# A change to a kernel

A Trainium2 kernel in raw Bass. Each change is traced through the code before it is run; then its result is given, and at the end why.

## The inputs

The reference program's inputs, by name, type and shape:

~~~text
x: float32 [16, 56, 128]
ctx_1024: float32 [16, 1500, 128]
L0_attn_Wqk_t: float32 [128, 128]
L0_attn_Wv_t: float32 [128, 128]
L0_attn_Wo_t: float32 [128, 128]
L0_attn_tau_t: float32 [16, 1, 1]
L0_attn_Wqk_c: float32 [128, 128]
L0_attn_Wv_c: float32 [128, 128]
L0_attn_Wo_c: float32 [128, 128]
L0_attn_tau_c: float32 [8, 1, 1]
L0_attn_ln1_w: float32 [128]
L0_attn_ln1_b: float32 [128]
L0_attn_ln2_w: float32 [128]
L0_attn_ln2_b: float32 [128]
L0_attn_gamma1: float32 [128]
L0_attn_gamma2: float32 [128]
L0_xattn_wq: float32 [128, 128]
L0_xattn_bq: float32 [128]
L0_xattn_wk: float32 [128, 128]
L0_xattn_bk: float32 [128]
L0_xattn_wv: float32 [128, 128]
L0_xattn_bv: float32 [128]
L0_xattn_wo: float32 [128, 128]
L0_xattn_bo: float32 [128]
L0_ffn_gate_w: float32 [8, 128]
L0_ffn_wg: float32 [8, 512, 128]
L0_ffn_wu: float32 [8, 512, 128]
L0_ffn_wd: float32 [8, 128, 512]
~~~

## The kernel

This version passes the check below. Parts that the changes do not touch are left out, as marked.

~~~python
from contextlib import ExitStack
import numpy as np
import concourse.bass as bass
from concourse import mybir
F32 = mybir.dt.float32
F32R = mybir.dt.float32r
ALU = mybir.AluOpType
ACT = mybir.ActivationFunctionType
AX = mybir.AxisListType
B, N, D, S = 16, 56, 128, 1500
H, DH = 16, 8
CH, CD = 8, 16
E, I = 8, 512
EPS = 1e-5
PAIRS = B // 2
PITCH = 64
HQ = H * N
HALF = HQ // 2
# ... lines 19 to 21 left out
QT7 = HQ // 128
IT = I // 128
TT = B * N // 128
GH = 4
GROUPS = H // GH
SHIFT_ROW = 3 * GH * DH
# ... lines 28 to 33 left out
        self.engine, self.sem, self.n = engine, sem, 0
# ... lines 35 to 40 left out
        self.engine = engine
        return self
def shape_constants():
    row = np.arange(128)
    ident = np.eye(128)
    head = (row[:, None] // DH == np.arange(H)[None, :]) * 1.0
    den = (row[:, None] == 32 * (row[None, :] // 32) + 16) * 1.0
    quarter = (row[:, None] // DH % 4 == np.arange(4)[None, :]) * 1.0
    block = np.where(row[:, None] // CD == row[None, :] // CD, 0.0, OFF_BLOCK)
    before = np.broadcast_to((np.arange(E)[None, :] < np.arange(E)[:, None]) * 1.0, (128, E, E)).reshape(128, -1)
    parts = {"ident": ident, "den": den, "block": block,
             "ones": np.ones((128, 128)), "head": head, "quarter": quarter, "before": before}
# ... lines 53 to 57 left out
    return np.concatenate(lots, axis=1), at
def build(nc, x_in, ctx_in, mats_in, rows_in, cols_in, gate_in, consts_in, const_at, wgu_in, wd_in, out):
    ctx = ExitStack()
    with ctx:
# ... lines 62 to 65 left out
        PS = ctx.enter_context(nc.psum_tensor("PS", [128, 8, 512], F32))
        X = sb("X", [128, PAIRS, D])
# ... lines 68 to 75 left out
        C = {n: consts[:, a:a + w] for n, (a, w) in const_at.items()}
# ... lines 77 to 81 left out
        Tb = T[:, :].rearrange("p (b n) -> p b n", n=PITCH)
# ... lines 83 to 90 left out
        def layernorm(dve, step, number, src, dst, ready):
# ... lines 92 to 99 left out
            for p in range(PAIRS):
                last = nc.vector.tensor_scalar(dst[:, p, :], src[:, p, :], moments[:, p, 0:1], rstd[:, p:p + 1],
                                               ALU.subtract, ALU.mult)
# ... lines 103 to 116 left out
        def exists(n, count):
            return not isinstance(n, int) or n < count
        def later(n, first):
            return not isinstance(n, int) or n >= first
# ... lines 121 to 125 left out
        values = sb("values", [KR, 2, KT, H // 2, 32])
# ... lines 127 to 135 left out
        STACK_DMAS = 3 * GROUPS
# ... lines 137 to 140 left out
        def load_ctx(sp, b, j):
            sp.dma_start(ctxT[:, j, :], ctx_in[bass.ds(b, 1), :, :].rearrange("a p k -> p (a k)")
                         ).then_inc(ctx_loaded[j], 16)
        def project_keys(pe, b, j, u, c, bank=MISC):
# ... lines 145 to 148 left out
        def project_values(pe, b, j, u, c, bank=MISC):
# ... lines 150 to 161 left out
        def read_keys(act, b, j, u, c, bank=MISC):
            if later(b, 1):
                act.wait_ge(k_lo_ready, KC * (b - 1) + c + 1)
            act.wait_ge(k_projected, KC * b + c + 1)
            k = slice(KW * c, KW * c + KW)
            if c == 0 and later(b, 2):
# ... lines 168 to 171 left out
        def split_keys(pool, b, j, u):
            if later(b, 2):
                pool.wait_ge(stack_loaded[j], 16 * STACK_DMAS * u)
            for c in range(KC):
                pool.wait_ge(k_ready, KC * b + c + 1)
                k = slice(KW * c, KW * c + KW)
                nc.gpsimd.tensor_tensor(k_lo[:, j, k], k_full[:, k], k_hi[:, j, k].bitcast(F32), ALU.subtract
                                        ).then_inc(k_lo_ready, 1)
        def read_values(dve, b, j, c, bank=MISC):
            dve.wait_ge(v_projected, KC * b + c + 1)
            if c == 0 and later(b, 2):
                dve.wait_ge(pv_done, KT * (b - 1))
            nc.vector.tensor_tensor(
                values[:, j, 4 * c:4 * c + 4, :, 0:2 * DH],
# ... lines 186 to 191 stand in the diff
        with s1:
            Z = sb1("Z", [128, PAIRS, D])
            Y = sb1("Y", [128, PAIRS, D])
            qkT = sb1("qkT", [128, PAIRS * 128])
            v_all = sb1("v_all", [N, B, D])
            coef = sb1("coef", [128, 3])
            scaled = sb1("scaled", [128, PAIRS * 128])
# ... lines 199 to 206 stand in the diff
            probsT = sb1("probsT", [N, 2, H, 128])
            heads_out = sb1("heads_out", [128, 2, 2, 4 * PITCH])
            wo_quarter = sb1("wo_quarter", [128, 4, D])
            wo_scaled = sb1("wo_scaled", [128, 2, D])
            gram_left = sb1("gram_left", [128, B, D])
            gram_right = sb1("gram_right", [128, B, D])
            gram = sb1("gram", [128, B, D])
            gmin = sb1("gmin", [128, B])
            gsum = sb1("gsum", [128, B])
# ... lines 216 to 226 left out
            qk_copied = sem("qk_copied")
            v_copied = sem("v_copied")
            blocks_dve = sem("blocks_dve")
            blocks_pool = sem("blocks_pool")
            logits_done = sem("logits_done")
            max_done = sem("max_done")
            shifted_ready = sem("shifted_ready")
# ... lines 234 to 253 left out
            mixed = sem("mixed")
            mixed_copied = sem("mixed_copied")
            outc_done = sem("outc_done")
            x1_ready = sem("x1_ready")
            HEADS = PS[:, 6, :]
# ... lines 259 to 270 stand in the diff
                    sp.dma_start(X[:, :, :], x_in).then_inc(x_loaded, 16)
                    sp.dma_start(consts[:, :], consts_in).then_inc(consts_loaded, 16)
                    sp.dma_start(cols[:, :], cols_in).then_inc(consts_loaded, 16)
                    sp.dma_start(rows[:, :, :], rows_in).then_inc(consts_loaded, 16)
                    sp.dma_start(mats[:, :, :], mats_in).then_inc(weights_loaded, 16)
# ... lines 276 to 279 left out
                def _(pool):
                    nc.gpsimd.memset(minus_half[:, :], -0.5).then_inc(eps_added, 1)
                    layernorm_power(pool, 0)
                    layernorm_power(pool, 1)
                    pool.wait_ge(consts_loaded, 48)
                    pool.wait_ge(scaled_ready, 1)
# ... lines 286 to 297 stand in the diff
                    def turn(p, j, u):
                        if exists(p + 3, PAIRS):
                            blocks(p + 3, 1 - j)
                    pipelined(pool, turn, PAIRS)
# ... lines 302 to 307 left out
                def _(act):
# ... lines 309 to 317 left out
                    def copy_qk(p, j):
                        if later(p, 2):
                            act.wait_ge(logits_done, p - 1)
                        nc.scalar.copy(qk_pair[:, j, :], qkT[:, bass.ts(p, 128)]).then_inc(qk_copied, 1)
                    def copy_v(p, j):
                        nc.scalar.copy(v_pair[:, j, :, :], v_all[:, bass.ts(p, 2), :]).then_inc(v_copied, 1)
                    def exp(p, j):
                        act.wait_ge(shifted_ready, p + 1)
                        nc.scalar.activation(probs[:, j, :], probs[:, j, :], ACT.Exp).then_inc(exp_ready, 1)
# ... lines 327 to 330 left out
                        nc.scalar.copy(v_all[:, 4 * c:4 * c + 4, :],
                                       PS[0:N, 4 + c, :].rearrange("p (b d) -> p b d", b=4)).then_inc(v_all_ready, 1)
                    act.wait_ge(v_all_ready, 4)
                    copy_v(0, 0)
# ... lines 335 to 340 stand in the diff
                            for c in range(2):
                                act.wait_ge(turned, 4 * p + 2 * a + c + 1)
                                h0 = 8 * a + 4 * c
# ... lines 344 to 351 stand in the diff
                        if exists(p + 2, PAIRS):
                            copy_v(p + 2, j)
                    pipelined(act, turn, PAIRS)
                    for c in range(KC):
                        read_keys(act, 0, 0, 0, c)
                    for c in range(2):
                        act.wait_ge(y_turned, c + 3)
                        once = PS[:, c, :].rearrange("p (b n) -> p b n", n=PITCH).unsqueeze(2)
                        nc.scalar.activation(T2[:, 8 * c:8 * c + 8, :, :], once.broadcast_to([128, B // 2, 2, PITCH]),
                                             ACT.Identity, bias=COL["ln2_b"], scale=COL["ln2_w"]).then_inc(y_copied, 1)
                    for c in range(4):
                        act.wait_ge(qkc_projected, c + 1)
                        r = slice(PITCH, 2 * PITCH)
# ... lines 365 to 382 left out
                def _(dve):
# ... lines 384 to 386 left out
                    layernorm(dve, step, 0, X, Z, z_ready)
# ... lines 388 to 390 left out
                    nc.vector.tensor_scalar(coef[:, 0:1], COL["tau_t"], 2.0 / DH ** 0.5, None, ALU.mult)
                    nc.vector.tensor_scalar(coef[:, 1:2], COL["tau_t"], -1.0 / DH ** 0.5, None, ALU.mult)
                    nc.vector.tensor_scalar(coef[:, 2:3], COL["tau_c"], -2.0 / N ** 0.5, None, ALU.mult
                                            ).then_inc(coef_ready, 1)
                    dve.wait_ge(coef_ready, 1)
                    dve.wait_ge(qk_read, 2)
                    nc.vector.tensor_scalar(scaled[:, :], qkT[:, :], coef[:, 0:1], None, ALU.mult)
# ... lines 398 to 425 stand in the diff
                        nc.vector.tensor_reduce(out=row_sum[:, j, :], in_=tile, axis=AX.X, op=ALU.add).then_inc(sum_done, 1)
                        dve.wait_ge(sum_done, p + 1)
                        nc.vector.reciprocal(row_sum[:, j, :], row_sum[:, j, :]).then_inc(inverse_done, 1)
                        dve.wait_ge(inverse_done, p + 1)
# ... lines 430 to 437 stand in the diff
                            step.mark(nc.vector.tensor_tensor(wo_scaled[:, 1, :], MAT["Wo_c"], ROW["gamma2"], ALU.mult))
                            step.wait()
                            for k in range(4):
                                last = nc.vector.tensor_scalar(wo_quarter[:, k, :], wo_scaled[:, 0, :],
                                                               C["quarter"][:, k:k + 1], None, ALU.mult)
# ... lines 443 to 461 stand in the diff
                    layernorm(dve, step, 2, Z, Y, y_ready)
                    step.mark(nc.vector.tensor_tensor(X[:, :, :], X[:, :, :], Z[:, :, :], ALU.add))
                    dve.wait_ge(left_filled, 1)
                    step.mark(nc.vector.memset(gram_left[PITCH // 2:PITCH, :, :], 0.0))
                    step.wait()
                    for c in range(4):
                        dve.wait_ge(qkc_projected, c + 1)
                        for side, r in ((gram_right, PITCH), (gram_left, N)):
# ... lines 470 to 472 left out
                    mask = C["block"].unsqueeze(1).broadcast_to([128, 8, D])
                    for c in range(2):
                        part = gram[:, 8 * c:8 * c + 8, :]
                        dve.wait_ge(gram_done, c + 1)
                        step.mark(nc.vector.scalar_tensor_tensor(
                            part, PS[:, 2 * c:2 * c + 2, :].rearrange("p a (b d) -> p (a b) d", b=4), coef[:, 2:3], mask,
                            ALU.mult, ALU.add))
                        step.wait()
                        nc.vector.tensor_reduce(out=gmin[:, 8 * c:8 * c + 8], in_=part, axis=AX.X, op=ALU.min
                                                ).then_inc(gram_shift, 1)
                    for c in range(2):
# ... lines 484 to 487 left out
                        nc.vector.tensor_tensor(part, part, total.unsqueeze(2).broadcast_to([128, 8, D]), ALU.mult
# ... lines 489 to 492 left out
                    for c in range(2):
                        dve.wait_ge(outc_done, c + 1)
                        nc.vector.tensor_tensor(X[:, 4 * c:4 * c + 4, :], X[:, 4 * c:4 * c + 4, :],
# ... lines 496 to 500 left out
                def _(pe):
                    def turn_tokens(number):
                        for c in range(2):
                            pe.wait_ge(y_ready, 2 * number + c + 1)
                            for p in range(4):
                                last = nc.tensor.transpose(PS[:, c, 128 * p:128 * p + 128], Y[:, 4 * c + p, :], C["ident"])
# ... lines 507 to 511 left out
                        pe.wait_ge(y_copied, c + 1)
                        nc.tensor.matmul(PS[:, 2 + c, :], MAT["Wqk_t"], T[:, c * 512:(c + 1) * 512], start=True, stop=True
                                         ).then_inc(qk_projected, 1)
                    for b in range(B):
                        mm = nc.tensor.matmul(PS[0:N, 4 + b // 4, 128 * (b % 4):128 * (b % 4) + 128], Tb[:, b, 0:N],
# ... lines 517 to 540 stand in the diff
                                                       probs[:, j, (8 * a + h) * N:(8 * a + h + 1) * N], C["ident"])
                            if h % 4 == 3:
                                last.then_inc(turned, 1)
                    def attend(p, j):
                        pe.wait_ge(v_all_ready, 4)
                        pe.wait_ge(v_copied, p + 1)
                        pe.wait_ge(turned_copied[1], p + 1)
                        for e in range(2):
                            for k in range(4):
                                last = nc.tensor.matmul(
                                    PS[32 * k:32 * k + 32, 6, 256 * e:256 * e + 256], v_pair[:, j, e, 32 * k:32 * k + 32],
                                    probsT[:, j, 4 * k:4 * k + 4, PITCH * e:PITCH * e + PITCH], start=True, stop=True)
                        last.then_inc(pv1_done, 1)
                    def project_heads(p, j):
                        pe.wait_ge(pv1_copied, p + 1)
                        if later(p, 1):
                            pe.wait_ge(out1_added, p)
                        if not isinstance(p, int) or p + 1 < PAIRS:
                            pe.wait_ge(probs_ready, p + 2)
                        for k in range(4):
                            for e in range(2):
                                last = nc.tensor.matmul(PS[PITCH * e:PITCH * e + PITCH, 7, 0:D],
                                                        heads_out[:, j, e, PITCH * k:PITCH * k + PITCH], wo_quarter[:, k, :],
# ... lines 564 to 572 stand in the diff
                    def turn(p, j, u):
                        if later(p, 1):
# ... lines 575 to 590 stand in the diff
                    first_keys(pe, 0)
                    turn_tokens(1)
                    pe.wait_ge(y_copied, 4)
                    for b in range(B):
                        twice = T2[:, b, :, :].rearrange("p a n -> p (a n)")
# ... lines 596 to 600 left out
                    for c in range(2):
                        nc.tensor.matmul(PS[:, 6 + c, :], MAT["Wv_c"], T2[:, 8 * c:8 * c + 8, 0, :], start=True, stop=True
                                         ).then_inc(vc_projected, 1)
                    for b in range(B):
# ... lines 605 to 607 left out
                        r = slice(0, PITCH + N)
# ... lines 609 to 623 left out
                    for c in range(2):
                        for p in range(4 * c, 4 * c + 4):
                            for e in range(2):
                                last = nc.tensor.matmul(
                                    PS[PITCH * e:PITCH * e + PITCH, 4 + c, 128 * (p % 4):128 * (p % 4) + 128],
                                    qkT[:, 128 * p + PITCH * e:128 * p + PITCH * e + PITCH], gram[:, 2 * p + e, :],
# ... lines 630 to 637 left out
        def load_gate_up(sp, e, j):
            sp.dma_start(w_gate_up[:, j, :], wgu_in[bass.ds(e, 1), :, :].rearrange("a p n -> p (a n)")
                         ).then_inc(gate_up_loaded[j], 16)
        def load_down(sp, e, j):
            sp.dma_start(w_down[:, j, :, :], wd_in[bass.ds(e, 1), :, :, :].rearrange("a p t n -> p (a t) n")
# ... lines 643 to 646 left out
        with s2:
# ... lines 648 to 653 left out
            HALF_TILES = [slice(0, -(-HALF // 128)), slice(-(-HALF // 128), QT7)]
# ... lines 655 to 683 left out
            def max_bank(b, n):
                return BANK_OF["max", n] if later(b, 1) else (n + 4) % 6
            def turn_bank(b, a):
                return bank("turn", a) if later(b, 1) else MISC
            q_all = sb2("q_all", [128, B * PITCH])
            Y2 = q_all[:, :].rearrange("p (a d) -> p a d", a=PAIRS)
            q_hi = sb2("q_hi", [128, B * PITCH], F32R)
            k_stack = sb2("k_stack", [SHIFT_ROW + 1, 2, GROUPS, S], F32R)
            q_block_hi = sb2("q_block_hi", [128, 2, HQ], F32R)
            q_copies = sb2("q_copies", [SHIFT_ROW, GROUPS, B, N], F32R)
            q_stack = sb2("q_stack", [128, 2, HQ], F32R)
            chunk_max = sb2("chunk_max", [128, QT7, KC])
            P = sb2("P", [KR, RING, HQ])
# ... lines 697 to 726 left out
            with nc.Block() as block:
                @block.sync
                def _(sp):
                    def load_stack(b, j):
# ... lines 731 to 734 left out
                        for q, part in enumerate((k_hi, k_lo, k_hi)):
                            for g in range(GROUPS):
                                sp.dma_start(k_stack[32 * q:32 * q + 32, j, g, :].bitcast(F32),
                                             part[32 * g:32 * g + 32, j, :].bitcast(F32)).then_inc(stack_loaded[j], 16)
                    def load_copies():
                        sp.wait_ge(q_split, 2)
                        for q, part in enumerate((q_hi[:, :].bitcast(F32), q_hi[:, :].bitcast(F32), q_all[:, :])):
                            for g in range(GROUPS):
                                sp.dma_start(q_copies[32 * q:32 * q + 32, g, :, :].bitcast(F32),
                                             part[32 * g:32 * g + 32].rearrange("p (b n) -> p b n", n=PITCH)
# ... lines 745 to 752 left out
                    for j in range(2):
                        for g in range(GROUPS):
# ... lines 755 to 761 left out
                    def period(b, j, u):
                        if exists(b + 1, B):
                            load_stack(b + 1, 1 - j)
                            load_shift(b + 1, 1 - j, 0)
                        if exists(b + 3, B):
                            sp.wait_ge(v_projected, KC * (b + 2))
                            load_ctx(sp, b + 3, 1 - j)
                        if exists(b + 1, B):
# ... lines 770 to 775 left out
                def _(pool):
# ... lines 777 to 779 left out
                    def blocks(b, j):
                        q = q_hi[:, :].bitcast(F32).rearrange("p (b n) -> p b n", n=PITCH)[:, bass.ds(b, 1), 0:N]
                        nc.gpsimd.tensor_tensor(q_block_hi[:, j, :].rearrange("p (h n) -> p h n", h=H),
                                                q.broadcast_to([128, H, N]),
                                                C["head"].unsqueeze(2).broadcast_to([128, H, N]), ALU.mult
                                                ).then_inc(q_blocks, 1)
                    def stack_queries(b, j):
                        lay = [SHIFT_ROW, GROUPS, GH, N]
                        own = C["quarter"][0:SHIFT_ROW, :].unsqueeze(1).unsqueeze(3).broadcast_to(lay)
                        nc.gpsimd.tensor_tensor(
                            q_stack[0:SHIFT_ROW, j, :].rearrange("p (g h n) -> p g h n", g=GROUPS, h=GH),
                            q_copies[:, :, bass.ds(b, 1), :].bitcast(F32).broadcast_to(lay), own, ALU.mult
                            ).then_inc(q_stacked, 1)
                    pool.wait_ge(q_split, 1)
                    blocks(0, 0)
                    blocks(1, 1)
                    pool.wait_ge(copies_loaded, 16 * STACK_DMAS)
                    stack_queries(0, 0)
                    def period(b, j, u):
                        if exists(b + 1, B):
                            if later(b, 1):
                                pool.wait_ge(s_done, KT * b)
                            stack_queries(b + 1, 1 - j)
                        if exists(b + 2, B):
                            pool.wait_ge(max_scored, QT7 * KC * (b + 1))
                            blocks(b + 2, j)
# ... lines 806 to 808 left out
                def _(act):
# ... lines 810 to 814 left out
                    def negate_rows(b, j, u, a):
                        if a == 0 and later(b, 2):
                            act.wait_ge(shift_loaded[j], 16 * QT7 * u)
                        act.wait_ge(max_turned, 2 * b + a + 1)
                        r = slice(0, HALF_TILES[a].stop - HALF_TILES[a].start)
                        nc.scalar.mul(neg_rows[r, j, a, :], turn_bank(b, a)[r, 0:128], -1.0).then_inc(rows_ready, 1)
                    def exps(b, t):
                        act.wait_ge(s_done, KT * b + t + 1)
                        if later(b, 1) or t >= RING:
                            act.wait_ge(pv_done, KT * b + t - RING + 1)
                        nc.scalar.activation(P[:, t % RING, :].rearrange("p (a n) -> p a n", a=2),
                                             PS[0:KR, 2 * (t % 2):2 * (t % 2) + 2, 0:HALF], ACT.Exp).then_inc(p_ready, 1)
# ... lines 827 to 832 left out
                    def period(b, j, u):
                        for t in range(KT):
                            exps(b, t)
                            if exists(b + 2, B) and t in KEY_SLOTS:
                                c = KEY_SLOTS.index(t)
                                read_keys(act, b + 2, j, u + 1, c, bank("key", c))
                            if exists(b + 1, B) and t in TURN_SLOTS:
                                negate_rows(b + 1, 1 - j, u if j == 0 else u + 1, TURN_SLOTS.index(t))
                            if t == SUMS_SLOT and later(b, 1):
# ... lines 842 to 845 left out
                def _(dve):
                    step = steps_of["dve"].again(dve)
                    layernorm(dve, step, 3, X, Y2, y2_ready)
                    dve.wait_ge(y2_ready, 2)
                    nc.vector.tensor_tensor(X[:, :, :], X[:, :, :], ROW["bo"].unsqueeze(1).broadcast_to([128, PAIRS, D]),
                                            ALU.add).then_inc(o_scaled, 1)
                    projected = PS[:, 2:4, :].rearrange("p a n -> p (a n)")
                    for c, part in enumerate((slice(0, 2 * PITCH), slice(2 * PITCH, B * PITCH))):
                        dve.wait_ge(q_projected, c + 1)
                        step.mark(nc.vector.tensor_scalar(q_all[:, part], projected[:, part], COL["bq"], DH ** -0.5,
                                                          ALU.add, ALU.mult))
# ... lines 857 to 859 left out
                        nc.vector.tensor_tensor(q_all[:, part], q_all[:, part], q_hi[:, part].bitcast(F32), ALU.subtract
                                                ).then_inc(q_split, 1)
                    def take_max(b, j, n):
                        dve.wait_ge(max_scored, QT7 * KC * b + n + 1)
                        nc.vector.tensor_reduce(out=chunk_max[:, n // KC, n % KC:n % KC + 1],
                                                in_=PS[:, max_bank(b, n), 0:KW], axis=AX.X, op=ALU.max
                                                ).then_inc(max_taken, 1)
                    def join_max(b, a):
                        tiles = HALF_TILES[a]
                        dve.wait_ge(max_taken, QT7 * KC * b + tiles.stop * KC)
                        if later(b, 1):
                            dve.wait_ge(max_turned, 2 * b)
                        nc.vector.tensor_reduce(out=max_turn[:, a, 0:tiles.stop - tiles.start], in_=chunk_max[:, tiles, :],
                                                axis=AX.X, op=ALU.max).then_inc(max_ready, 1)
# ... lines 874 to 879 left out
                    def invert(b, a):
                        half = slice(2 * N * a, 2 * N * a + 2 * N)
                        dve.wait_ge(den_done, b + 1)
                        nc.vector.reciprocal(heads_out2[:, half], DEN[:, half]).then_inc(den_inverted, 1)
                    def scale_heads(b):
                        dve.wait_ge(den_inverted, 2 * b + 2)
                        nc.vector.tensor_tensor(heads_out2[:, :], heads_out2[:, :], heads_sum[:, :], ALU.mult
                                                ).then_inc(o_scaled, 1)
                    def residual(b, j, u):
                        dve.wait_ge(out_done, b + 1)
                        r = slice(PITCH * j, PITCH * j + N)
                        nc.vector.tensor_tensor(X[r, bass.ds(u, 1), :], X[r, bass.ds(u, 1), :],
                                                OUT2[r, :].unsqueeze(1), ALU.add).then_inc(x2_ready, 1)
                    take_chunks(0, 0, range(QT7 * KC))
                    take_chunks(1, 1, range(AHEAD))
                    def period(b, j, u):
                        for t in range(KT):
                            first, second, third = max_chunks(t)
                            mb, mj = max_batch(b, j, t)
                            if exists(mb, B):
                                take_chunks(mb, mj, first)
                            if exists(b + 1, B) and t in VALUE_SLOTS:
                                c = VALUE_SLOTS.index(t)
                                read_values(dve, b + 1, 1 - j, c, bank("value", c))
                            if later(b, 1):
# ... lines 905 to 910 left out
                            if exists(mb, B):
# ... lines 912 to 919 left out
                def _(pe):
                    pe.wait_ge(v_ready, KC)
                    first_keys(pe, 1)
                    for c in range(2):
                        pe.wait_ge(y2_ready, c + 1)
                        for p in range(4):
                            last = nc.tensor.transpose(PS[:, c, 128 * p:128 * p + 128], Y2[:, 4 * c + p, :], C["ident"])
# ... lines 927 to 936 left out
                    def max_scores(b, j, n):
# ... lines 938 to 941 left out
                        if later(b, 1):
# ... lines 943 to 950 left out
                    def turn_max(b, a):
                        pe.wait_ge(max_ready, 2 * b + a + 1)
                        if later(b, 1):
# ... lines 954 to 956 left out
                        nc.tensor.transpose(turn_bank(b, a)[:, 0:128], max_turn[:, a, :], C["ident"]).then_inc(max_turned, 1)
                    def scores(b, j, u, t):
# ... lines 959 to 962 left out
                        if later(b, 1) or t >= 2:
                            pe.wait_ge(p_ready, KT * b + t - 1)
                        if t == KT - 1 and exists(b + 2, B):
                            pe.wait_ge(k_lo_ready, KC * (b + 3))
                        for g in range(GROUPS):
                            o = g % 2 * GH * N
                            last = nc.tensor.matmul(PS[0:KR, 2 * (t % 2) + g // 2, o:o + GH * N],
                                                    k_stack[:, j, g, KR * t:KR * t + KR],
                                                    q_stack[0:SHIFT_ROW + 1, j, g * GH * N:(g + 1) * GH * N],
                                                    start=True, stop=True)
                        last.then_inc(s_done, 1)
                    def weigh(b, j, t):
                        pe.wait_ge(p_ready, KT * b + t + 1)
                        if t == 0:
                            if later(b, 1):
# ... lines 978 to 987 left out
                    def denominators(b):
                        pe.wait_ge(o_copied, b + 1)
                        nc.tensor.matmul(DEN, C["den"], heads_sum[:, :], start=True, stop=True
                                         ).then_inc(den_done, 1)
                    def project_out(b, j):
                        pe.wait_ge(o_scaled, b + 2)
                        take_bank(BANK_OF["out", 0], (x2_ready, b + 1))
                        for n in range(4):
                            last = nc.tensor.matmul(OUT2[PITCH * j:PITCH * j + N, :], heads_out2[:, N * n:N * n + N],
# ... lines 997 to 1008 left out
                    pe.wait_ge(ones_loaded, 16 * 2 * GROUPS)
                    def period(b, j, u):
# ... lines 1011 to 1013 left out
                        for t in range(KT):
# ... lines 1015 to 1017 left out
                            if exists(mb, B):
                                for n in first:
                                    max_scores(mb, mj, n)
                            if exists(b + 2, B) and t in KEY_SLOTS:
# ... lines 1022 to 1024 left out
                            if exists(b + 1, B) and t in VALUE_SLOTS:
# ... lines 1026 to 1028 left out
                            if later(b, 1):
# ... lines 1030 to 1033 left out
                            if exists(b + 1, B) and t in TURN_SLOTS:
                                turn_max(b + 1, TURN_SLOTS.index(t))
                            if exists(mb, B):
                                for n in second:
                                    max_scores(mb, mj, n)
                            if t in WEIGH_SLOTS:
                                q = WEIGH_SLOTS.index(t) - 1
                                for w in range(QUAD):
                                    if q >= 0:
                                        weigh(b, j, QUAD * q + w)
                                    elif later(b, 1):
                                        weigh(b - 1, 1 - j, KT - QUAD + w)
                            if exists(mb, B):
# ... lines 1047 to 1056 left out
        with s3:
# ... lines 1058 to 1065 left out
            gated = sb3("gated", [128, 2, HALF])
# ... lines 1067 to 1110 left out
            with nc.Block() as block:
                @block.sync
                def _(sp):
                    sp.wait_ge(y3_ready, 2)
                    for b, n, tile, row, size in moves:
                        r0 = PITCH * (b % 2) + n
                        sp.dma_start(X3[row:row + size, tile, :], X[r0:r0 + size, b // 2, :]).then_inc(moved, 16)
                    def period(e, j, u):
                        if not isinstance(e, int) or e + 1 < E:
                            if later(e, 1):
# ... lines 1121 to 1131 left out
                def _(pool):
                    def split(e, j):
                        pool.wait_ge(w_rounded, e + 1)
                        nc.gpsimd.tensor_tensor(w_lo[:, j, :], w_gate_up[:, j, :], w_hi[:, j, :].bitcast(F32), ALU.subtract
# ... lines 1136 to 1143 left out
                def _(act):
                    def round_weights(e, j, u):
                        if later(e, 2):
# ... lines 1147 to 1151 left out
                    for c in range(2):
                        act.wait_ge(y3_turned, c + 1)
                        rows_, part = slice(c * HALF, (c + 1) * HALF), PS[:, c, :].rearrange("p (b n) -> p b n", n=PITCH)
                        for dst in (T_hi, T3):
                            last = nc.scalar.copy(dst[:, rows_].rearrange("p (b n) -> p b n", n=N), part[:, :, 0:N])
                        last.then_inc(y3_copied, 1)
                    def period(e, j, u):
                        for k in range(UNITS):
                            act.wait_ge(gate_done, UNITS * e + k + 1)
                            if later(e, 1) or k >= 2:
                                act.wait_ge(hidden_ready, UNITS * e + k - 1)
                            nc.scalar.activation(gated[:, k % 2, :], PS[:, k % 2, 0:HALF], ACT.Silu
# ... lines 1164 to 1171 left out
                def _(dve):
                    step = steps_of["dve"].again(dve)
                    dve.wait_ge(x2_ready, B)
                    layernorm(dve, step, 4, X, Y3, y3_ready)
                    dve.wait_ge(y3_copied, 2)
                    for c in range(2):
                        part = slice(c * HALF, (c + 1) * HALF)
                        nc.vector.tensor_tensor(T_lo[:, part], T3[:, part], T_hi[:, part].bitcast(F32), ALU.subtract
                                                ).then_inc(*((summed, FREE_BANKS) if c == 0 else (t_split, 1)))
                    def route(k):
                        all_pairs = [128, TT, E, E]
                        if k == 0:
# ... lines 1184 to 1187 left out
                            nc.vector.tensor_reduce(out=best[:, :], in_=logit[:, :, :], axis=AX.X, op=ALU.max)
                            other = logit[:, :, :].unsqueeze(2).broadcast_to(all_pairs)
                            own = logit[:, :, :].unsqueeze(3).broadcast_to(all_pairs)
                            nc.vector.tensor_tensor(beats[:, :, :, :], other, own, ALU.is_gt)
                            step.mark(nc.vector.tensor_tensor(ties[:, :, :, :], other, own, ALU.is_equal))
                        if k == 1:
                            step.wait()
                            nc.vector.tensor_tensor(weight[:, :, :], logit[:, :, :],
                                                    best[:, :].unsqueeze(2).broadcast_to([128, TT, E]), ALU.subtract
                                                    ).then_inc(route_shifted, 1)
                            before = C["before"].rearrange("p (e f) -> p e f", e=E).unsqueeze(1).broadcast_to(all_pairs)
# ... lines 1199 to 1234 left out
                    def period(e, j, u):
                        for k in range(UNITS):
# ... lines 1237 to 1239 left out
                            nc.vector.tensor_tensor(
                                hidden[:, j, t, c * HALF:(c + 1) * HALF], gated[:, k % 2, :], PS[:, 2 + k % 2, 0:HALF],
                                ALU.mult).then_inc(hidden_ready, 1)
# ... lines 1243 to 1333 left out
~~~

## The check

Each version is built for the chip and then run in the instruction-level simulator with its race detector on. The run must end, and the outputs must be finite and agree with the reference within bounds. A version can fail by a data race, a semaphore race, a deadlock, NaN or inf, wrong values, a read of memory that it has not written, or a refusal by the build. The simulator fills memory that was never written with NaN and refuses most reads of bytes that still belong to an earlier tile.

## Change 1, to the kernel above

~~~diff
--- before.py
+++ after.py
@@ -186,6 +186,7 @@
                 bank[0:KR, :].rearrange("p (t g d) -> p t g d", t=4, g=H // 2),
                 ROW["bv"][0:KR].rearrange("p (g d) -> p g d", g=H // 2).unsqueeze(1)
                 .broadcast_to([KR, 4, H // 2, 2 * DH]), ALU.add).then_inc(v_ready, 1)
+        GW = GH * N
         s1 = ExitStack()
         def sb1(name, shape, dt=F32):
             return s1.enter_context(nc.sbuf_tensor(name, shape, dt))
@@ -199,8 +200,9 @@
             squared = sb1("squared", [128, PAIRS * 128])
             qk_pair = sb1("qk_pair", [128, 2, 128])
             v_pair = sb1("v_pair", [N, 2, 2, D])
-            q_block = sb1("q_block", [128, 2, 2, HQ])
-            q_square = sb1("q_square", [128, 2, 2, HQ])
+            q_block = sb1("q_block", [128, 2, 2, GW])
+            q_square = sb1("q_square", [128, 2, 2, GW])
+            T2 = sb1("T2", [128, B, 2, PITCH])
             row_max = sb1("row_max", [128, 2, H])
             row_sum = sb1("row_sum", [128, 2, H])
             probs = sb1("probs", [128, 2, HQ])
@@ -259,12 +261,10 @@
             OUT1 = PS[:, 7, 0:D]
             def batch_block(src, p, e):
                 v = src[:, :].rearrange("q (b n) -> q b n", n=PITCH)
-                return v[:, bass.ds(2 * p + e, 1), 0:N].broadcast_to([128, H, N])
+                return v[:, bass.ds(2 * p + e, 1), 0:N].broadcast_to([128, GH, N])
             def by_head(tile):
                 return tile.rearrange("p (h n) -> p h n", n=N)
-            T2 = q_block[:, :, :, :].rearrange("p a e n -> p (a e n)")[:, 0:2 * B * PITCH].rearrange(
-                "p (b a n) -> p b a n", b=B, a=2)
-            HEAD_MASK = C["head"].unsqueeze(2).broadcast_to([128, H, N])
+            QUARTER_MASK = C["quarter"].unsqueeze(2).broadcast_to([128, GH, N])
             with nc.Block() as block:
                 @block.sync
                 def _(sp):
@@ -286,12 +286,13 @@
                     def blocks(p, j):
                         if later(p, 2):
                             pool.wait_ge(logits_done, p - 1)
-                        if later(p, 1):
-                            nc.gpsimd.tensor_tensor(by_head(q_block[:, j, 0, :]), batch_block(scaled, p, 0), HEAD_MASK,
-                                                    ALU.mult)
+                        if later(p, 2):
+                            for e in range(2):
+                                nc.gpsimd.tensor_tensor(by_head(q_block[:, j, e, :]), batch_block(scaled, p, e),
+                                                        QUARTER_MASK, ALU.mult)
                         for e in range(2):
                             last = nc.gpsimd.tensor_tensor(by_head(q_square[:, j, e, :]), batch_block(squared, p, e),
-                                                           HEAD_MASK, ALU.mult)
+                                                           QUARTER_MASK, ALU.mult)
                         last.then_inc(blocks_pool, 1)
                     for p in range(3):
                         blocks(p, p % 2)
@@ -335,6 +336,8 @@
                     copy_v(1, 1)
                     exp(0, 0)
                     def turn(p, j, u):
+                        if exists(p + 1, PAIRS):
+                            exp(p + 1, 1 - j)
                         if exists(p + 2, PAIRS):
                             copy_qk(p + 2, j)
                         for a in range(2):
@@ -344,8 +347,6 @@
                                 last = nc.scalar.copy(probsT[:, j, h0:h0 + 4, :],
                                                       PS[0:N, 4 + c, :].rearrange("p (h n) -> p h n", h=4))
                             last.then_inc(turned_copied[a], 1)
-                            if a == 0 and exists(p + 1, PAIRS):
-                                exp(p + 1, 1 - j)
                         act.wait_ge(pv1_done, p + 1)
                         nc.scalar.copy(heads_out[:, j, :, :], HEADS.rearrange("p (e n) -> p e n", e=2)
                                        ).then_inc(pv1_copied, 1)
@@ -398,28 +399,24 @@
                     nc.vector.scalar_tensor_tensor(squared[:, :], qkT[:, :], coef[:, 1:2], qkT[:, :], ALU.mult, ALU.mult
                                                    ).then_inc(scaled_ready, 1)
                     def blocks(p, j):
-                        if later(p, 2):
-                            dve.wait_ge(logits_done, p - 1)
-                        for e in range(1 if later(p, 1) else 0, 2):
+                        for e in range(2):
                             last = nc.vector.tensor_tensor(by_head(q_block[:, j, e, :]), batch_block(scaled, p, e),
-                                                           HEAD_MASK, ALU.mult)
+                                                           QUARTER_MASK, ALU.mult)
                         last.then_inc(blocks_dve, 1)
-                    def logit_half(j, a):
-                        return by_head(PS[:, 2 * j + a, 0:HALF])
+                    def by_group(tile):
+                        return tile.rearrange("p (g h) -> p g h", g=GROUPS)
                     def shift(p, j):
                         dve.wait_ge(logits_done, p + 1)
-                        for a in range(2):
-                            last = nc.vector.tensor_reduce(out=row_max[:, j, 8 * a:8 * a + 8], in_=logit_half(j, a),
-                                                           axis=AX.X, op=ALU.max)
-                        last.then_inc(max_done, 1)
+                        logits = PS[:, 0:GROUPS, 0:GW].rearrange("p g (h n) -> p g h n", h=GH)
+                        nc.vector.tensor_reduce(out=by_group(row_max[:, j, :]), in_=logits, axis=AX.X, op=ALU.max
+                                                ).then_inc(max_done, 1)
                         dve.wait_ge(max_done, p + 1)
                         if later(p, 2):
                             dve.wait_ge(turned, 4 * (p - 1))
-                        for a in range(2):
-                            last = nc.vector.tensor_tensor(
-                                by_head(probs[:, j, a * HALF:(a + 1) * HALF]), logit_half(j, a),
-                                row_max[:, j, 8 * a:8 * a + 8].unsqueeze(2).broadcast_to([128, 8, N]), ALU.subtract)
-                        last.then_inc(shifted_ready, 1)
+                        nc.vector.tensor_tensor(
+                            probs[:, j, :].rearrange("p (g h n) -> p g h n", g=GROUPS, h=GH), logits,
+                            by_group(row_max[:, j, :]).unsqueeze(3).broadcast_to([128, GROUPS, GH, N]), ALU.subtract
+                            ).then_inc(shifted_ready, 1)
                     def normalise(p, j):
                         dve.wait_ge(exp_ready, p + 1)
                         tile = by_head(probs[:, j, :])
@@ -430,8 +427,8 @@
                         nc.vector.tensor_tensor(tile, tile, row_sum[:, j, :].unsqueeze(2).broadcast_to([128, H, N]),
                                                 ALU.mult).then_inc(probs_ready, 1)
                     dve.wait_ge(scaled_ready, 1)
-                    for p in range(3):
-                        blocks(p, p % 2)
+                    for p in range(2):
+                        blocks(p, p)
                         if p == 1:
                             dve.wait_ge(weights_loaded, 32)
                             nc.vector.tensor_tensor(wo_scaled[:, 0, :], MAT["Wo_t"], ROW["gamma1"], ALU.mult)
@@ -443,19 +440,18 @@
                             last.then_inc(wo_ready, 1)
                     shift(0, 0)
                     normalise(0, 0)
+                    shift(1, 1)
                     def add_heads(p):
                         dve.wait_ge(out1_done, p + 1)
                         nc.vector.tensor_tensor(Z[:, bass.ds(p, 1), :], Z[:, bass.ds(p, 1), :], OUT1.unsqueeze(1), ALU.add
                                                 ).then_inc(out1_added, 1)
                     def turn(p, j, u):
-                        if exists(p + 1, PAIRS):
-                            shift(p + 1, 1 - j)
-                        if exists(p + 3, PAIRS):
-                            blocks(p + 3, 1 - j)
                         if later(p, 1):
                             add_heads(p - 1)
                         if exists(p + 1, PAIRS):
                             normalise(p + 1, 1 - j)
+                        if exists(p + 2, PAIRS):
+                            shift(p + 2, j)
                     pipelined(dve, turn, PAIRS)
                     add_heads(PAIRS - 1)
                     dve.wait_ge(out1_added, PAIRS)
@@ -517,24 +513,26 @@
                                               MAT["Wv_t"], start=True, stop=True)
                         if b % 4 == 3:
                             mm.then_inc(v1_projected, 1)
-                    def logit_products(p, j, a):
-                        if a == 0:
+                    def logit_products(p, j):
+                        if not later(p, 2):
                             pe.wait_ge(blocks_dve, p + 1)
-                            pe.wait_ge(blocks_pool, p + 1)
-                            pe.wait_ge(qk_copied, p + 1)
-                            if later(p, 2):
-                                pe.wait_ge(shifted_ready, p - 1)
-                        for e in range(2):
-                            nc.tensor.matmul(PS[PITCH * e:PITCH * e + PITCH, 2 * j + a, 0:HALF],
-                                             qk_pair[:, j, PITCH * e:PITCH * e + PITCH],
-                                             q_block[:, j, e, a * HALF:(a + 1) * HALF], start=True, stop=False)
-                    def logit_squares(p, j, a):
-                        for e in range(2):
-                            last = nc.tensor.matmul(PS[PITCH * e:PITCH * e + PITCH, 2 * j + a, 0:HALF],
-                                                    C["ones"][:, 0:PITCH],
-                                                    q_square[:, j, e, a * HALF:(a + 1) * HALF], start=False, stop=True)
-                        if a == 1:
-                            last.then_inc(logits_done, 1)
+                        pe.wait_ge(blocks_pool, p + 1)
+                        pe.wait_ge(qk_copied, p + 1)
+                        if later(p, 1):
+                            pe.wait_ge(shifted_ready, p)
+                        for g in range(GROUPS):
+                            r = slice(32 * g, 32 * g + 32)
+                            for e in range(2):
+                                rows_ = slice(PITCH * e, PITCH * e + PITCH)
+                                nc.tensor.matmul(PS[rows_, g, 0:GW], qk_pair[r, j, rows_],
+                                                 q_block[r, j, e, :], start=True, stop=False)
+                    def logit_squares(p, j):
+                        for g in range(GROUPS):
+                            r = slice(32 * g, 32 * g + 32)
+                            for e in range(2):
+                                last = nc.tensor.matmul(PS[PITCH * e:PITCH * e + PITCH, g, 0:GW],
+                                                        C["ones"][r, 0:PITCH], q_square[r, j, e, :], start=False, stop=True)
+                        last.then_inc(logits_done, 1)
                     def turn_probs(p, j, a):
                         for h in range(8):
                             last = nc.tensor.transpose(PS[0:N, 4 + h // 4, 128 * (h % 4):128 * (h % 4) + 128],
@@ -564,9 +562,8 @@
                                                         start=(k == 0), stop=(k == 3))
                         last.then_inc(out1_done, 1)
                     for p in range(2):
-                        for a in range(2):
-                            logit_products(p, p, a)
-                            logit_squares(p, p, a)
+                        logit_products(p, p)
+                        logit_squares(p, p)
                     pe.wait_ge(v_all_ready, 4)
                     pe.wait_ge(wo_ready, 1)
                     pe.wait_ge(probs_ready, 1)
@@ -575,16 +572,12 @@
                             project_heads(p - 1, 1 - j)
                         turn_probs(p, j, 0)
                         if exists(p + 2, PAIRS):
-                            logit_products(p + 2, j, 0)
+                            logit_products(p + 2, j)
                         pe.wait_ge(turned_copied[0], p + 1)
                         if exists(p + 2, PAIRS):
-                            logit_squares(p + 2, j, 0)
+                            logit_squares(p + 2, j)
                         turn_probs(p, j, 1)
-                        if exists(p + 2, PAIRS):
-                            logit_products(p + 2, j, 1)
                         attend(p, j)
-                        if exists(p + 2, PAIRS):
-                            logit_squares(p + 2, j, 1)
                     pipelined(pe, turn, PAIRS)
                     project_heads(PAIRS - 1, 1)
                     pe.wait_ge(out1_added, PAIRS)
~~~

### Trace

1. Hunks in order.
 - `GW = GH * N` is 224.
 - `q_block` and `q_square` shrink from 896 to 224 columns per (j, e). `T2` becomes its own tensor.
 - `batch_block` broadcasts to 4 heads; `QUARTER_MASK` replaces `HEAD_MASK`; the `T2` alias goes.
 - Pool `blocks` writes both halves of `q_block` for p ≥ 2 and `q_square` for all p.
 - ACT moves `exp(p + 1, 1 - j)` to the start of the turn.
 - DVE `blocks` runs for p = 0, 1 only. `shift` reads banks 0 to 3 in one reduce and one subtract. `shift(1, 1)` precedes the loop and `shift(p + 2, j)` ends each turn.
 - PE `logit_products` and `logit_squares` use 32-row slices, bank g for group g, and wait on `shifted_ready` at p.
 - The PE prologue and turn call them whole, without halves.

2. Space. Each of `q_block` and `q_square` drops from 2·2·896·4 = 14336 bytes to 3584 per partition. `T2` adds 16·2·64·4 = 8192. The net is 13312 bytes less, so space is no concern.

3. Is every byte of the new `T2` written before it is read? ACT writes `T2[:, 8 * c:8 * c + 8, :, :]` for c = 0, 1, which is all 16 batches, both copies and all 64 columns. PE reads `T2[:, b, :, :]` only after `pe.wait_ge(y_copied, 4)`. Dropping the alias also removes any overlap with `q_block`.

4. Is the arithmetic the same? `quarter` is `row // DH % 4 == h`. In rows 32g to 32g+31, row 32g+8h+d is kept in column block h, and that is head 4g+h. Contracting over those 32 rows gives the logits of heads 4g to 4g+3 in bank g, columns h·56+n. The other rows of the old full-height mask contributed zeros. `q_square` with `C["ones"][r, 0:PITCH]` sums the same eight rows per head. Both operands of each product start at partition 32g.

5. Are those matmuls legal? Operand starts are 0, 32, 64, 96 and output starts are 0 and 64. The Trainium skill's tensor engine page allows operand and output starts at 0/32/64/96 and describes 32-row slices in distinct row groups. The output is 224 fp32, 896 bytes, inside one 2 KiB bank. Lhs columns are 64, in `qk_pair[r, j, rows_]` and `ones` alike.

6. Do row tiles collide in a bank? The skill's PSUM page warns that two row tiles must not write one bank × quadrant at once. Here row tile g writes only bank g, in products and in squares. Row tiles that may overlap therefore have different banks. e = 0 and e = 1 are column tiles, on quadrants 0-1 and 2-3. The turns write banks 4 and 5, `attend` bank 6 and `project_heads` bank 7.

7. Does accumulation survive? `start=True` for e = 0 clears bank g, quadrants 0-1; e = 1 clears quadrants 2-3. The squares follow with `start=False` on the same columns. Between them in a turn comes only the wait on `turned_copied[0]`, and no other start in banks 0-3. The sum is intact.

8. First use of banks 0-3. Pair 0 now also writes banks 2 and 3, which held the qk projection. DVE's `dve.wait_ge(qk_read, 2)` precedes `scaled`, which precedes `blocks_dve`, and PE waits `pe.wait_ge(blocks_dve, p + 1)` for p = 0. Banks 0 and 1 were drained before the projection through `y_copied`. These reads are ordered.

9. Single buffering: can PE overwrite logits that DVE still reads? `pe.wait_ge(shifted_ready, p)` for p ≥ 1. Pair 1 waits for 1 (shift 0 done), pair 2 for 2, pair 7 for 7. The subtract that raises it is the last reader of the banks, after the reduce and its `max_done` wait. In the other direction DVE waits `logits_done` at p+1, raised on the last squares matmul; the PE page has matmuls completing in order. No bank conflict is left.

10. Who builds `q_block`? Pairs 0, 1: DVE `blocks(p, p)`, with slots not yet used, so the removed `logits_done` wait is not needed. Pairs 2 to 7: Pool, after `pool.wait_ge(logits_done, p - 1)`; pair 2 waits for 1, pair 3 for 2, which releases the slot and also follows DVE's earlier write through PE's wait. `blocks_pool` is raised on the last `q_square` instruction. Each core works its instructions in turn, so that completion covers the earlier `q_block` writes. PE skips `blocks_dve` only when `later(p, 2)`. Pool reads `scaled` after `scaled_ready`.

11. `probs` reuse. `shift(p + 2, j)` rewrites slot j. It waits `turned` at 4(p+1): four increments per pair mean all transposes of pairs up to p are done. Shift 2 waits for 4, shift 7 for 24 and so covers pair 5. `row_max` slot j is read by the previous subtract on the same queue, and `shifted_ready` for it lies behind the `logits_done` chain that DVE waits on. That closes the overwrite.

12. DVE operands. `logits` is [128, 4, 4, 56] in PSUM, max into `by_group(row_max)` [128, 4, 4]. The subtract has one PSUM input, with `row_max` broadcast [128, 4, 4, 56] from SBUF. Three free dimensions also occur in `beats`. A read across banks is allowed; `gram` reads two.

13. Is there a deadlock at the start? PE does pair 0, then waits `shifted_ready` 1. DVE runs blocks 0, 1 and the `wo` scaling, then `shift(0, 0)` on `logits_done` 1. PE goes on to pair 1. DVE `normalise(0, 0)` needs `exp(0, 0)`; ACT reaches it after the v copies, which PE issued before the logits. `shift(1, 1)` needs `logits_done` 2, which does not depend on it. This start runs through.

14. Turn 0: ACT `exp(1, 1)` waits `shifted_ready` 2, met by `shift(1, 1)`; then `copy_qk(2)` waits `logits_done` 1. PE transposes pair 0, then products for pair 2 wait `shifted_ready` 2, `qk_copied` 3, `blocks_pool` 3: each comes from work already possible. DVE normalises 1, then `shift(2, 0)` waits `logits_done` 3 and `turned` 4, from this PE turn.

15. Middle turn p = 3: PE `project_heads(2)` waits `probs_ready` 4, from DVE turn 2, and `out1_added` 2. DVE turn 3 `add_heads(2)` waits `out1_done` 3 from that PE step. ACT `exp(4)` needs `shifted_ready` 5, DVE turn 2's last step, which needs `logits_done` 5 and `turned` 12 from PE turn 2. PE products 5 need `shifted_ready` 5 and ACT's `copy_qk(5)`. All edges point backwards.

16. End: PE turn 5 makes logits 7, DVE turn 5 shifts 7, ACT turn 6 exponentiates it, DVE turn 6 normalises it. Turn 7 only adds heads. Afterwards PE waits `out1_added` at 8, which follows shift 7 on the DVE queue, so later users of banks 0-3 come after their readers.

17. Left-out lines, such as the body of `pipelined` and any other use of `HEAD_MASK`, cannot be judged. No printed line shows a fault. The riskiest new access is the single set of logit banks, closed by `pe.wait_ge(shifted_ready, p)`. The new 32-row operands keep some risk at build. The forecast is a pass.

Verdict before the run: it passes the check (chance of passing: 84 in 100).

### Result

The version passed the check. It also gave the right result on a Trainium2 chip.

## Why change 1 passed

A near version failed with a data race:

~~~text
PsumBankConflict: PSUM bank conflict (core 0): DVE READ(PS) and the earlier PE WRITE(PS) both use PSUM bank 0, partitions 0-31, and nothing orders them: the earlier instruction is PE instruction #43 and engine DVE is only synchronized with PE instructions through #42.
Prior Instruction I-699 :  PE Matmult wait:S[qk_copied]>=2 out=[dt.float32@PS_set+256:[[4096, 64], [1, 224]]] in=[dt.float32@q_block_set+448:[[896, 32], [1, 224]], dt.float32@qk_pair_set+128:[[256, 32], [1, 64]]] start_tensor_calc=True stop_tensor_calc=False tile_size=(32, 64) tile_position=(0, 0) 
[cut]
~~~

From that version to this one (the hunks that bear on the fault; 6 others are left out):

~~~diff
--- before.py
+++ after.py
@@ -408,5 +408,5 @@
                     def shift(p, j):
                         dve.wait_ge(logits_done, p + 1)
-                        logits = PS[:, 0:GROUPS, 256 * j:256 * j + GW].rearrange("p g (h n) -> p g h n", h=GH)
+                        logits = PS[:, 0:GROUPS, 0:GW].rearrange("p g (h n) -> p g h n", h=GH)
                         nc.vector.tensor_reduce(out=by_group(row_max[:, j, :]), in_=logits, axis=AX.X, op=ALU.max
                                                 ).then_inc(max_done, 1)
@@ -513,19 +514,23 @@
                         if b % 4 == 3:
                             mm.then_inc(v1_projected, 1)
-                    def logits(p, j):
+                    def logit_products(p, j):
                         if not later(p, 2):
                             pe.wait_ge(blocks_dve, p + 1)
                         pe.wait_ge(blocks_pool, p + 1)
                         pe.wait_ge(qk_copied, p + 1)
-                        if later(p, 2):
-                            pe.wait_ge(shifted_ready, p - 1)
-                        for left, right in ((qk_pair[:, j, :], q_block), (None, q_square)):
-                            for g in range(GROUPS):
-                                r = slice(32 * g, 32 * g + 32)
-                                for e in range(2):
-                                    rows_ = slice(PITCH * e, PITCH * e + PITCH)
-                                    last = nc.tensor.matmul(PS[rows_, g, 256 * j:256 * j + GW],
-                                                            C["ones"][r, 0:PITCH] if left is None else left[r, rows_],
-                                                            right[r, j, e, :], start=left is not None, stop=left is None)
+                        if later(p, 1):
+                            pe.wait_ge(shifted_ready, p)
+                        for g in range(GROUPS):
+                            r = slice(32 * g, 32 * g + 32)
+                            for e in range(2):
+                                rows_ = slice(PITCH * e, PITCH * e + PITCH)
+                                nc.tensor.matmul(PS[rows_, g, 0:GW], qk_pair[r, j, rows_],
+                                                 q_block[r, j, e, :], start=True, stop=False)
+                    def logit_squares(p, j):
+                        for g in range(GROUPS):
+                            r = slice(32 * g, 32 * g + 32)
+                            for e in range(2):
+                                last = nc.tensor.matmul(PS[PITCH * e:PITCH * e + PITCH, g, 0:GW],
+                                                        C["ones"][r, 0:PITCH], q_square[r, j, e, :], start=False, stop=True)
                         last.then_inc(logits_done, 1)
                     def turn_probs(p, j, a):
~~~

The easiest place to break is the logits' PSUM, now one set of banks 0 to 3 shared by all pairs. PE must not write pair p there while DVE still reads pair p-1. The line that keeps it right is `pe.wait_ge(shifted_ready, p)` under `if later(p, 1):`. `shifted_ready` is raised on the subtract, the last reader of those banks, so pair 1 waits for 1 and pair 7 for 7.

The near version kept two slots in one bank, `256 * j:256 * j + GW`, and waited only `if later(p, 2): pe.wait_ge(shifted_ready, p - 1)`. Pair 1 thus had no wait on pair 0's readers. The message fits: the blamed Matmult I-699 writes `PS_set+256` from `q_block_set+448`, which is slot j = 1 (2·224 = 448), in bank 0, and waits on `qk_copied` at 2. DVE is synchronised through PE #42, likely the matmul that raised `logits_done` for pair 0; #43 follows it. The DVE read is likely `shift(0, 0)`; the message does not name it.

The deciding rule stands in the message and in the Trainium skill's PSUM page: two engines in one bank and quadrant collide even at disjoint columns. A chip run of the near version is not run here.

The trace in hindsight. The forecast was right. Step 9 decided it: it asked whether PE could overwrite logits that DVE still reads and closed that with `pe.wait_ge(shifted_ready, p)`, the line whose weaker form the near version shows failing. Step 13 has one slip: PE issued the v projections before the logits, while the v copies are ACT's (`nc.scalar.copy`). Recounted: 13312 bytes saved, `turned` 4 and 24 for shifts 2 and 7, `turned` 12 and `shifted_ready` 5 at turn 3. Step 8 rests partly on the unprinted increment of `qk_read`; step 17 left open the body of `pipelined`, other uses of `HEAD_MASK` and the build of the 32-row operands. The simulator pass settles these for the checker, and the correct chip result supports the 32-row matmuls there.

To carry over. When PSUM slots are merged into shared banks, check that the writer waits for the reader of the pair immediately before, since two engines conflict per bank and quadrant even at disjoint columns.
